# A change to a kernel

A Trainium2 kernel in raw Bass. Each change is traced through the code before it is run; then its result is given, and at the end why.

## The inputs

From the reference program:

~~~python
kernel_name = 'mk_recurrent_d1_jaxref_r4_e15d0d'
_drawn_inputs = setup_inputs
def setup_inputs(seed: int=0):
    np.random.seed(seed)
    _w = jnp.asarray
    def _L0_attn_setup():
        import jax, jax.numpy as jnp
        import numpy as np
        import math
        N_EMBD = 256
        N_HEAD = 16
        HEAD_DIM = N_EMBD // N_HEAD
        BLOCK_SIZE = 512
        ROPE_BASE = 10000.0
        B, T = (4, 512)
        def _rope_cache(n_pos):
            theta = 1.0 / ROPE_BASE ** (jnp.arange(0, HEAD_DIM, 2, dtype=jnp.float32) / HEAD_DIM)
            idx_theta = jnp.arange(n_pos, dtype=jnp.float32)[:, None] * theta[None, :]
            return (jnp.cos(idx_theta), jnp.sin(idx_theta))
        def _apply_rope(x):
            cos, sin = _rope_cache(x.shape[1])
            cos = cos[None, :, None, :]
            sin = sin[None, :, None, :]
            xs = x.reshape(*x.shape[:-1], HEAD_DIM // 2, 2)
            x0, x1 = (xs[..., 0], xs[..., 1])
            out = jnp.stack([x0 * cos - x1 * sin, x1 * cos + x0 * sin], axis=-1)
            return out.reshape(x.shape)
        key = jax.random.key(seed)
        ks = jax.random.split(key, 5)
        x = jax.random.normal(ks[0], (B, T, N_EMBD), dtype=jnp.float32)
        s1 = 1.0 / math.sqrt(N_EMBD)
        W_attn = jax.random.uniform(ks[1], (N_EMBD, 3 * N_EMBD), jnp.float32, -s1, s1)
        b_attn = jax.random.uniform(ks[2], (3 * N_EMBD,), jnp.float32, -s1, s1)
        W_proj = jax.random.uniform(ks[3], (N_EMBD, N_EMBD), jnp.float32, -s1, s1)
        b_proj = jax.random.uniform(ks[4], (N_EMBD,), jnp.float32, -s1, s1)
        return {'x': x, 'W_attn': W_attn, 'b_attn': b_attn, 'W_proj': W_proj, 'b_proj': b_proj}
    _L0_attn_in = _L0_attn_setup()
    def _L0_ffn_setup():
        import jax, jax.numpy as jnp
        import numpy as np
        DIM = 256
        HIDDEN = 768
        SCALE = 1.0 / 127.0
        def _dequant(w_int, dtype):
            return w_int.astype(dtype) * jnp.asarray(SCALE, dtype)
        key = jax.random.key(seed)
        k_x, k_g, k_u, k_d = jax.random.split(key, 4)
        x = jax.random.normal(k_x, (4, 512, DIM), dtype=jnp.float32)
        w_gate = jax.random.randint(k_g, (HIDDEN, DIM), -127, 128, dtype=jnp.int32)
        w_up = jax.random.randint(k_u, (HIDDEN, DIM), -127, 128, dtype=jnp.int32)
        w_down = jax.random.randint(k_d, (DIM, HIDDEN), -127, 128, dtype=jnp.int32)
        return {'x': x, 'w_gate': w_gate, 'w_up': w_up, 'w_down': w_down}
    _L0_ffn_in = _L0_ffn_setup()
    _d = {'L0_attn_x': _L0_attn_in['x'], 'L0_attn_W_attn': _L0_attn_in['W_attn'], 'L0_attn_b_attn': _L0_attn_in['b_attn'], 'L0_attn_W_proj': _L0_attn_in['W_proj'], 'L0_attn_b_proj': _L0_attn_in['b_proj'], 'L0_ffn_w_gate': _L0_ffn_in['w_gate'], 'L0_ffn_w_up': _L0_ffn_in['w_up'], 'L0_ffn_w_down': _L0_ffn_in['w_down']}
    _x0 = _d['L0_attn_x']
    _d['L0_attn_x'] = jax.random.normal(jax.random.fold_in(jax.random.key(seed), 1), (8, 1024, 256), dtype=_x0.dtype)
    del _x0
    return _d
def setup_inputs(seed=0):
    import zlib
    import numpy as np
    out = dict(_drawn_inputs(seed))
    spreads = {}
    factors = {}
    for name, (base, spread) in spreads.items():
        noise = np.random.default_rng([zlib.crc32(name.encode()), seed]).standard_normal(out[name].shape)
        drawn = base * np.exp(spread * noise) if base else spread * noise
        out[name] = jnp.asarray(drawn.astype(out[name].dtype))
    for name, factor in factors.items():
        out[name] = (out[name] * factor).astype(out[name].dtype)
    return out
~~~

## The kernel

This version passes the check below. Parts that the changes do not touch are left out, as marked.

~~~python
import numpy as np
import concourse.bass as bass
from concourse import mybir
from contextlib import ExitStack
B, T, C, H, D, HID = 8, 1024, 256, 16, 16, 768
P = 128
TT = T // P
GROUPS, GH = 4, 4
STEPS = 9
MIXED = 2
CH = 512
PARTS = 3
MROW = PARTS * D
LOW_ROW = (2, 1)
TROW = MROW
MAXROW = TROW + TT
FAR = 65504.0
SIDE = 64
LEAD = 12
NST, NRING, NSET = 3, 4, 3
# ... lines 21 to 31 left out
def width(qc, kb):
    return (qc + 1) * CH - max(qc * CH, kb * P)
def placed(n):
    found, at = [], 0
    for qc, kb in BLOCKS[n]:
        found.append((qc, kb, at))
        at += width(qc, kb)
    assert at == CH
    return found
# ... lines 41 to 44 left out
def item_segments():
# ... lines 46 to 48 left out
    found = {}
    for n, kinds in enumerate(ITEMS):
        for half, kind in enumerate(kinds):
            c, p = rest[kind].pop(0)
            found[n, half] = {"A": [(4 * c + 2, c * CH, 3 * P, p), (4 * c, c * CH, P, p)],
                              "B": [(4 * c + 1, c * CH, 2 * P, k) for k in range(2)],
                              "E": [(4 * c + 3, c * CH, 4 * P, p)],
                              "F": [(c, 0, CH, p)]}[kind]
    assert not any(rest.values())
    return found
SEGMENTS = item_segments()
TASKS = {
    0: [("DN", 1, 2), ("YS", 3, 0), ("YS", 3, 1)],
    1: [("XC", 0), ("UPG", 0, 0)],
    2: [("V", 0, 1), ("LNS", 0)],
    3: [("XC", 1), ("YG", 1), ("DN", 1, 3)],
    4: [("YR", 1), ("LNS", 1), ("UPG", 0, 1), ("UPU", 0, 0)],
    5: [("LNS", 2), ("UPU", 0, 1), ("YB", 1), ("YC", 1), ("V", 1, 1), ("LNS", 3)],
    6: [("LNR",), ("V", 1, 0)],
    7: [("UPG", 0, 2), ("YN", 1, 0), ("MT", 1), ("YS", 0, 0), ("YN", 1, 1)],
    8: [("UPU", 0, 2)],
    9: [("LNA", 1), ("UPG", 0, 3)],
    10: [("UPU", 0, 3), ("LNA", 2)],
    11: [("LNA", 5), ("UPG", 0, 4)],
    12: [("FP", 0)],
    13: [("UPU", 0, 4)],
    14: [("YS", 0, 1), ("UPG", 0, 5), ("UPU", 0, 5)],
    15: [("LNA", 6), ("LNA", 3), ("FP", 1), ("LNA", 7), ("FP", 2), ("LNA", 4), ("LNA", 0)],
    16: [("UPG", 1, 0), ("MT", 2)],
    17: [("YS", 1, 0), ("TX", 0, 1), ("TX", 0, 0), ("TX", 1, 1), ("UPG", 1, 1)],
# ... lines 79 to 82 left out
    22: [("YR", 0), ("UPU", 1, 0), ("UPU", 1, 1)],
    23: [("UPG", 1, 2)],
    24: [("YB", 0), ("QK", 1, 1, 0), ("YC", 0), ("UPU", 1, 2)],
    25: [("FP", 3), ("MT", 3)],
    26: [("UPG", 1, 3), ("UPU", 1, 3)],
    27: [("YS", 2, 0), ("YN", 0, 0), ("UPG", 1, 4)],
    28: [("YS", 2, 1), ("UPU", 1, 4)],
    29: [("UPG", 1, 5)],
    30: [("YN", 0, 1), ("UPU", 1, 5)],
# ... lines 92 to 97 left out
SLOTS = GROUPS * STEPS
PRO_LN = [("LNS", p) for p in range(4)] + [("LNR",)] + [("LNA", tt) for tt in range(TT)]
FRONT = sorted([e for e, found in SEGMENTS.items() if all(t < 4 for t, _, _, _ in found)],
               key=lambda e: any(p for _, _, _, p in SEGMENTS[e]))
# ... lines 102 to 107 left out
def beside(items, tasks, each):
    found = []
    while items or tasks:
        found += tasks[:1] + items[:each]
        items, tasks = items[each:], tasks[1:]
    return found
# ... lines 114 to 123 left out
END_FROM = 16
END_TASKS = {
    9: [("YT", 0, 0)],
    15: [("YT", 1, 0), ("YT", 0, 1)],
    16: [("MT", 2), ("UPG", 1, 0)],
    17: [("FP", 3)],
    18: [("DN", 0, 0)],
    19: [("UPG", 1, 1), ("DN", 0, 1), ("YT", 1, 1), ("DN", 0, 2)],
    20: [("DN", 0, 3)],
    21: [("UPU", 1, 0)],
    22: [("UPU", 1, 1)],
    24: [("UPU", 1, 2)],
    25: [("UPG", 1, 2), ("UPG", 1, 3), ("UPU", 1, 3), ("MT", 3), ("UPG", 1, 4), ("UPU", 1, 4)],
    26: [("YT", 2, 0), ("UPG", 1, 5), ("UPU", 1, 5)],
# ... lines 138 to 144 left out
    return task[0] in ("LNS", "LNR", "LNA", "TX", "QK") or task[0] == "YS" and task[1] < 3 \
        or task[0] in PAIR and task[1] == 0 or task in (("V", 0, 0), ("MT", 0))
# ... lines 147 to 149 left out
def tasks_at(kind, slot):
    found = [] if kind == "last" and slot >= END_FROM else TASKS.get(slot, [])
    found = found + END_TASKS.get(slot, []) * (kind == "last")
    return [t for t in found if not (kind == "first" and of_last(t)) and not (kind == "last" and of_next(t))]
def has_max(kind, slot):
    return kind != "last" or slot + LEAD < SLOTS
LAG = {
    "scalar": {"TX": 0, "QD": 0, "QK": 0, "UPG": 0, "UPU": 0, "V": 0, "DN": 0, "FT": 0, "FP": 0, "MT": 0},
    "vector": {"TX": 0, "QK": 0, "UPG": 0, "DN": 0, "FT": 0, "YT": 0, "LNS": 0, "BP": 0, "YR": 1},
    "gpsimd": {"LNR": 2, "LNA": 0, "XC": 1, "UPU": 2, "HI": 4, "LO": 4, "FP": 2, "FP_G": 2, "FP_X": 4, "YN": 1, "YH": 1, "YL": 2},
    "sync": {"QK": 2, "MT": 0, "FP": 5, "YS": 0, "YG": 0, "YB": 0, "YC": 1},
}
PART_OF = {"HI": "UPU", "LO": "UPU", "FP_G": "FP", "FP_X": "FP", "YH": "YN", "YL": "YN"}
def parts_at(engine, kind, slot, half):
    found = []
    for name, late in sorted(LAG[engine].items(), key=lambda item: -item[1]):
        at = 2 * slot + half - late
        if at >= 0 and at % 2 == 0:
            found += [(name,) + t[1:] for t in tasks_at(kind, at // 2) if t[0] == PART_OF.get(name, name)]
    return found
def parts_of(engine, tasks):
    return [(name,) + t[1:] for t in tasks for name in LAG[engine] if t[0] == PART_OF.get(name, name)]
for _lags in LAG.values():
    for _slot, _tasks in list(TASKS.items()) + list(END_TASKS.items()):
        for _t in _tasks:
            for _name, _late in _lags.items():
                assert _t[0] != PART_OF.get(_name, _name) or 2 * _slot + _late < 2 * SLOTS, _t
# ... lines 177 to 180 left out
def names_of(kind, t):
    if t[0] == "MX":
        return (0, 1)
    return () if t[0] in ("LNS", "LNR", "LNA", "XC", "YS") + PAIR else ("",)
ORDER = {"pro": PRO, "epi": EPI}
for _kind in ("first", "mid", "last"):
    ORDER[_kind] = [t for slot in range(SLOTS)
                    for t in maxima_at(_kind, slot, 0) + tasks_at(_kind, slot) + maxima_at(_kind, slot, 1)]
class Tally:
    def __init__(self, events):
        self.seen = {k: [e for t in ORDER[k] for e in events(k, t)] for k in ORDER}
        n = {k: len(v) for k, v in self.seen.items()}
        self.base = {"pro": 0, "first": n["pro"], "mid": n["pro"] + n["first"]}
        self.each = n["mid"]
        self.base["last"] = self.base["mid"] + (B - 2) * self.each
        self.base["epi"] = self.base["last"] + n["last"]
    def at(self, kind, i, event):
        k = self.base[kind] + self.seen[kind].index(event) + 1
        return k + (i - 1) * self.each if kind == "mid" else k
def bank_uses():
    of = {}
    for kind in ORDER:
        n = 0
        for t in ORDER[kind]:
            for name in names_of(kind, t):
                of[kind, t, name] = n % NRING
                n += 1
    return of
BANK = bank_uses()
HID_SCALE = 0.25 * OUT_UNIT * QSCALE ** 3
NEWTON = 3
SCALE_STEPS = 14
RSTD_STEPS = 2 + 4 * NEWTON
LN_EACH = 2 * TT + RSTD_STEPS
USES = [Tally(lambda k, t, b=b: [(t, name) for name in names_of(k, t) if BANK[k, t, name] == b])
# ... lines 216 to 221 stand in the diff
def last_max(kind, i, t):
    u = 0 if kind == "pro" else t[1] or GROUPS
    return kind, i, [e for e in ORDER[kind] if e[0] == "MX" and max_of(kind, 0, e[1])[0] == u][-1]
def tanh_before(kind, i, task):
    k = BY["UPG+DN"].seen[kind].index(task) - 2
    if k >= 0:
        return kind, i, BY["UPG+DN"].seen[kind][k]
    before = body_before(kind, i)
    return None if before == ("pro", 0) else before + (BY["UPG+DN"].seen[before[0]][k],)
def th_buffer(kind, task):
    return BY["UPG+DN"].seen[kind].index(task) % 2
def pair_unit(i, g):
    return 4 * (i - (g == GROUPS - 1)) + g
def pairs_before(i, kt):
    return 2 * (i - kt) + kt
def pair_units(i, kt):
    return 4 * (i - kt) + 2 * kt + 2
def pair_number(i, kt, qc):
    return 4 * (i - kt) + 2 * kt + qc + 1
def turned(kind, task):
    return kind == "epi" or task[-1] == "end"
def own_batch(i, task):
    return i if task[-1] == "end" else i - 1
def mt_before(kind, i, task):
    g = task[1]
    if g != 1:
        return kind, i, ("MT", (g - 1) % GROUPS)
    return body_before(kind, i) + (("MT", 0),)
def ln_number(kind, i):
# ... lines 251 to 260 left out
def build_program(nc, x, w_attn, b_attn, w_proj, b_proj, w_gate_t, w_up_t, w_down_t, rope_cos, rope_sin, out):
# ... lines 262 to 265 left out
    parts_dram = nc.dram_tensor("parts_scratch", (2, 2, P, PARTS, T), fp16).ap()
    x_tiles = x.rearrange("b (t p) c -> b p t c", p=P)
    out_tiles = out.rearrange("b (t p) c -> b p t c", p=P)
    with ExitStack() as ctx:
        def sb(name, shape, dt):
            return ctx.enter_context(nc.sbuf_tensor(name, shape, dt))
        def sem(name):
            return ctx.enter_context(nc.semaphore(name))
        w16 = sb("w16", [P, 2, 2, 3 * C], fp16)
        w_pr = sb("w_pr", [P, 2, C], fp32)
        w_ga = sb("w_ga", [P, 2, HID], bf16)
        w_up = sb("w_up", [P, 2, HID], bf16)
        w_dn = sb("w_dn", [P, HID // P, C], bf16)
        b_four = sb("b_four", [4, P], fp32)
        cos_four = sb("cos_four", [4, SIDE], fp32)
        sin_four = sb("sin_four", [4, SIDE], fp32)
        b_tmp = sb("b_tmp", [4, 4, SIDE], fp32)
# ... lines 283 to 296 left out
        tri = sb("tri", [P, CH], fp32)
        parts = sb("parts", [P, 2, 2, T], fp16)
        xn = sb("xn", [P, TT, C], fp32)
        xh = sb("xh", [P, 2, T], fp16)
        xl = sb("xl", [P, 2, T], fp16)
        xh1 = sb("xh1", [P, 2, CH], fp16)
        xl1 = sb("xl1", [P, 2, CH], fp16)
# ... lines 304 to 306 left out
        pexp = sb("pexp", [P, NSET * GH, CH], fp32)
        yT = sb("yT", [P, 2, CH], fp32)
        yn = sb("yn", [P, TT, C], fp32)
        yp, rb = (yn[:, 4 * k:4 * k + 4, :].rearrange("p (q t) c -> p q (t c)", q=2) for k in range(2))
        ynT = sb("ynT", [P, 2, 2, 2, CH], fp16)
# ... lines 312 to 319 left out
        hT = sb("hT", [P, 2, HID // P, CH], fp16)
        th = sb("th", [P, 2, CH], fp32)
        ga = sb("ga", [P, 2, CH], fp32)
        ups = sb("ups", [P, 2, CH], fp32)
        hf = sb("hf", [P, 2, CH], fp32)
# ... lines 325 to 345 left out
        high_of = [th[:, u, 0:CH // 2].bitcast(fp16) for u in range(2)]
        bv_wide = ga[:, 0, 0:2 * P].rearrange("p (k n) -> p k n", k=2)
        st = ctx.enter_context(nc.psum_tensor("st", [P, NST, CH], fp32))
        ring = ctx.enter_context(nc.psum_tensor("ring", [P, NRING, CH], fp32))
        acc = ctx.enter_context(nc.psum_tensor("acc", [P, CH], fp32))
        x_in = sem("x_in")
        x_first = [sem(f"x_first{h}") for h in range(2)]
        w_in = {n: sem("w_in_" + n) for n in ("attn", "rope", "bias", "proj", "gate", "up", "down", "bias_v", "rest",
                                              "bias_two", "rope_four")}
        w_ready = sem("w_ready")
        w_high = sem("w_high")
        w_low = sem("w_low")
        w_chain = sem("w_chain")
        b_chain = sem("b_chain")
        b_turned = sem("b_turned")
        b_spread = sem("b_spread")
        b_dir_chain = sem("b_dir_chain")
        pick_ready = sem("pick_ready")
        low_chain = sem("low_chain")
        wide_high = sem("wide_high")
        wide_low = sem("wide_low")
        warm_ready = sem("warm_ready")
        qd_high = sem("qd_high")
        kc_in = sem("kc_in")
        kr_in = sem("kr_in")
        sub_done = sem("sub_done")
        bv_ready = sem("bv_ready")
        pr_high = sem("pr_high")
        pr_low = sem("pr_low")
        yt_high = sem("yt_high")
        bp_chain = sem("bp_chain")
        const_ready = sem("const_ready")
# ... lines 378 to 383 stand in the diff
        ring_free = [sem(f"ring_free{b}") for b in range(NRING)]
        qk_high = sem("qk_high")
        k_const = sem("k_const")
        scale_chain = sem("scale_chain")
        wmax_turned = sem("wmax_turned")
        nb_ready = sem("nb_ready")
        parts_out = [sem("q_parts_out"), sem("k_parts_out")]
        stack_in = [sem(f"stack_in{g}") for g in range(GROUPS)]
        mp_chain = sem("mp_chain")
        mrow_in = [sem(f"mrow_in{g}") for g in range(GROUPS)]
        st_ready = sem("st_ready")
        exp_done = sem("exp_done")
        tri_done = sem("tri_done")
        tri_ready = sem("tri_ready")
        pv_done = sem("pv_done")
        acc_out = sem("acc_out")
        yrec_ready = sem("yrec_ready")
        y_moved = [sem(f"y_moved{q}") for q in range(2)]
        sums_in = sem("sums_in")
        inv_ready = sem("inv_ready")
        inv_out = sem("inv_out")
        rb_in = sem("rb_in")
        y_scaled = sem("y_scaled")
        y_high = sem("y_high")
        y_low = sem("y_low")
        const0 = sem("const0")
        th_ready = sem("th_ready")
        h_full = sem("h_full")
        h_high = sem("h_high")
        h_low = sem("h_low")
# ... lines 414 to 422 left out
        def turn(eng, we, wo, cos, sin, tmp, chain, base=0, scale=None):
            for dst, a, b in ((tmp[0], we, cos), (tmp[1], wo, sin), (tmp[2], wo, cos), (tmp[3], we, sin)):
                if scale is None:
                    last = eng.tensor_tensor(dst, a, b, ALU.mult)
                else:
                    last = eng.scalar_tensor_tensor(out=dst, in0=a, scalar=scale, in1=b, op0=ALU.mult, op1=ALU.mult)
            last.then_inc(chain, 1)
# ... lines 430 to 432 left out
        def wide(part, which, kt, cols):
            rows = w_wide[:, part, which, kt, :, :].rearrange("p q (a n) -> p (q a) n", a=2)[:, :, 0:MROW]
            return (rows.rearrange("p q (d r) -> p q d r", r=PARTS),
# ... lines 436 to 459 left out
        def bank(kind, task, name=""):
            return BANK[kind, task, name]
        def use(kind, i, task, name=""):
            return USES[bank(kind, task, name)].at(kind, i, (task, name))
        def wait_ready(eng, kind, i, task, name=""):
            eng.wait_ge(ring_ready[bank(kind, task, name)], use(kind, i, task, name))
        def wait_done(eng, kind, i, task, name=""):
            eng.wait_ge(ring_free[bank(kind, task, name)], use(kind, i, task, name))
        def load_stack(eng, pause, i, g, which, stores):
# ... lines 469 to 472 left out
            rows = parts_dram[g // 2, which, 64 * (g % 2):64 * (g % 2) + 64, :, :]
            sides = rows.rearrange("(p a d) r n -> a (d r) p n", a=2, d=D)
            for a in range(2):
                eng.dma_start(stack[SIDE * a:SIDE * a + MROW, g, :, :], sides[a]).then_inc(stack_in[g], 16)
        def rows_of_maxima(eng, g, sides):
            for a in sides:
                for part in range(2):
                    row = SIDE * a + MAXROW + part
                    first = 2 * TT * (2 * a + part)
                    eng.dma_start(q_st[row:row + 1, g, :, :].rearrange("o p (t n) -> o (p t) n", t=TT),
                                  mT[first:first + 2 * TT, :]).then_inc(mrow_in[g], 16)
        def run(engine, body, prologue, epilogue):
            prologue()
            body("first", 0)
            for i in range(1, B - 1):
                body("mid", i)
            body("last", B - 1)
# ... lines 490 to 497 left out
        def _(sp):
# ... lines 499 to 522 left out
            def lasting_rows(g0, g1, done):
                for stack, source, n in ((q_st, q_rows, TT), (k_st, k_rows, TT + 2)):
                    for a in range(2):
                        row = SIDE * a + TROW
# ... lines 527 to 534 left out
            def store_out(kind, i, t):
                tp = t[1]
                buf = tp % 2
                if kind == "epi":
# ... lines 539 to 544 left out
            def move_y(i, g, qc):
# ... lines 546 to 551 left out
                sp.dma_start(sums_dram[GH * (g % 2):GH * (g % 2) + GH, qc * CH:qc * CH + CH], yT[D:P:32, qc, :]).then_inc(y_moved[qc], 16)
# ... lines 553 to 571 left out
            def task(kind, i, t):
                if t[0] == "YS":
                    move_y(i, *t[1:])
                if t[0] == "YG":
                    gather_sums(i, *t[1:])
                if t[0] == "YB":
                    store_inverse(i, *t[1:])
                if t[0] == "YC":
                    spread_inverse(i, *t[1:])
                if t[0] == "QK":
                    _, hf_, which, c = t
                    if t == [u for u in BY["QK"].seen[kind] if u[1:3] == (hf_, which)][-1]:
                        store_parts(kind, i, hf_, which)
                        if hf_ == 0 and t == [u for u in BY["QK"].seen[kind] if u[1] == 0][-1]:
                            for g in range(2):
                                load_stacks(i + 1, g, 2 * i + 3)
                if t[0] == "MT":
                    store_maxima(kind, i, t[1])
                if t[0] == "FP":
                    store_out(kind, i, t)
                    if kind == "last" and t == ("FP", 3):
                        load_xo(i, 0)
                        load_xo(i, 1)
                    if t[1] < 2:
                        load_xo(own_batch(i, t), t[1] + 2)
            def prologue():
# ... lines 598 to 601 left out
                sp.dma_start(cos_four[:, :], rope_cos[0:1, :].rearrange("o (t n) -> (o t) n", n=SIDE))\
                    .then_inc(w_in["rope_four"], 16)
                sp.dma_start(sin_four[:, :], rope_sin[0:1, :].rearrange("o (t n) -> (o t) n", n=SIDE))\
# ... lines 605 to 629 left out
            def body(kind, i):
                for slot in range(SLOTS):
                    for half in range(2):
                        if half == 0 and slot == 0:
                            load_stacks(i, 2, 2 * i + 2)
                            if kind != "last":
# ... lines 636 to 638 left out
                            if kind != "first":
# ... lines 640 to 645 left out
            def epilogue():
                for t in parts_of("sync", EPI):
                    task("epi", B, t)
# ... lines 649 to 652 left out
        def _(pe):
            def take(kind, i, task, name=""):
                b = bank(kind, task, name)
                wait(pe, ring_free[b], use(kind, i, task, name) - 1)
                return ring[:, b, :], ring_ready[b]
            def scores(i, g, n, p):
# ... lines 659 to 662 left out
                for qc, kb, at in placed(n):
                    w = width(qc, kb)
                    q0 = (qc + 1) * CH - w
                    for a in range(2):
# ... lines 667 to 669 left out
                        rows = slice(SIDE * a, SIDE * a + MAXROW + 2)
                        mm = nc.tensor.matmul(st[:, (GH * n + 2 * p + a) % NST, at:at + w],
                                              k_st[rows, g, p, kb * P:(kb + 1) * P],
                                              q_st[rows, g, p, q0:q0 + w], start=True, stop=True)
                        if at + w == CH:
                            mm.then_inc(st_ready, 1)
            def maxima(kind, i, slot, half):
                _, g, s = max_of(kind, i, slot)
                t_ring = ("MX", slot, half)
                found = SEGMENTS[s, half]
                if (s, half) == (0, 0) and (kind, g) != ("pro", 0):
                    batch_of = 0 if kind == "pro" else i + (slot + LEAD) // SLOTS
# ... lines 682 to 686 left out
                for k, (t, k0, w, p) in enumerate(found):
                    for a in range(2):
                        if k == 0:
                            dst, ready = take(kind, i, t_ring, a)
                        else:
                            b = bank(kind, t_ring, a)
                            dst, ready = ring[:, b, :], ring_ready[b]
                        rows = slice(SIDE * a, SIDE * a + (MROW if whole else MAXROW))
                        mm = nc.tensor.matmul(dst[:, at:at + w], q_st[rows, g, p, t * P:(t + 1) * P],
                                              k_st[rows, g, p, k0:k0 + w], start=k == 0,
                                              stop=k == len(found) - 1)
                        if k == len(found) - 1:
                            mm.then_inc(ready, 1)
                    at += w
            def values(i, g, n):
# ... lines 702 to 708 left out
                found = value_blocks(n)
                for k, (m, block_) in enumerate(found):
                    qc, kb, at = placed(m)[block_]
                    w = width(qc, kb)
                    for j in range(GH):
                        mm = nc.tensor.matmul(acc[32 * j:32 * j + D + 1, CH - w:CH], v_pad[:, kb, GH * g + j, :],
                                              pexp[:, GH * (m % NSET) + j, at:at + w],
                                              start=k == 0 and n in (0, MIXED + 1),
                                              stop=k == len(found) - 1 and n in (MIXED, STEPS - 1))
                mm.then_inc(pv_done, 1)
            def products(dst, pairs):
                for k, (left, right) in enumerate(pairs):
                    mm = nc.tensor.matmul(dst, left, right, start=k == 0, stop=k == len(pairs) - 1)
                return mm
            def task(kind, i, t):
                if t[0] == "TX":
                    _, kt, c = t
                    pe.wait_ge(xn_ready, BY["LNA"].at(kind, i, [u for u in BY["LNA"].seen[kind] if u[1] // 4 == c][-1]))
                    dst, ready = take(kind, i, t)
                    for tt in range(4):
                        mm = nc.tensor.transpose(dst[:, tt * P:(tt + 1) * P],
                                                 xn[:, 4 * c + tt, kt * P:(kt + 1) * P], ident[:, :])
                    mm.then_inc(ready, 1)
                if t[0] == "QK":
                    _, hf_, which, c = t
# ... lines 734 to 736 left out
                    dst, ready = take(kind, i, t)
                    cols = slice(which * C + hf_ * P, which * C + hf_ * P + P)
                    toks = slice(c * CH, (c + 1) * CH)
                    products(dst, [pair for kt in range(2)
                                   for pair in ((w16[:, 0, kt, cols], xh[:, kt, toks]), (w16[:, 0, kt, cols], xl[:, kt, toks]),
                                                (w16[:, 1, kt, cols], xh[:, kt, toks]))]).then_inc(ready, 1)
                if t[0] == "QD":
                    _, which, p, c = t
                    for kt in range(2):
                        wait_done(pe, kind, i, ("TX", kt, c))
                    dst, ready = take(kind, i, t)
                    toks = slice(c * CH, (c + 1) * CH)
                    high, low_ = ([w_wide[:, part, which, kt, p, :] for kt in range(2)] for part in range(2))
                    products(dst, [pair for kt in range(2)
                                   for pair in ((high[kt], xh[:, kt, toks]), (high[kt], xl[:, kt, toks]),
                                                (low_[kt], xh[:, kt, toks]))]).then_inc(ready, 1)
                if t[0] == "V":
                    _, hf_, tq = t
                    dst, ready = take(kind, i, t)
                    cols = slice(2 * C + hf_ * P, 2 * C + hf_ * P + P)
                    for tt in range(4):
                        toks = slice((4 * tq + tt) * P, (4 * tq + tt + 1) * P)
                        mm = products(dst[:, tt * P:(tt + 1) * P],
                                      [pair for kt in range(2)
                                       for pair in ((xh[:, kt, toks], w16[:, 0, kt, cols]),
                                                    (xh[:, kt, toks], w16[:, 1, kt, cols]),
                                                    (xl[:, kt, toks], w16[:, 0, kt, cols]))])
                    mm.then_inc(ready, 1)
                if t[0] in ("UPG", "UPU"):
                    _, c, m = t
                    w = w_ga if t[0] == "UPG" else w_up
                    if t == ("UPG", 1, 0):
                        pe.wait_ge(xc_done, 2 * (i + 1))
                    dst, ready = take(kind, i, t)
                    high, low = (xh1, xl1) if c else (xh, xl)
                    products(dst, [(w[:, kt, m * P:(m + 1) * P], xpart[:, kt, 0:CH])
                                   for kt in range(2) for xpart in (high, low)]).then_inc(ready, 1)
                if t[0] == "DN":
                    c, tt = t[1:3]
                    if tt == 0:
                        pe.wait_ge(h_low, BY["UPU"].at(kind, i, ("UPU", c, HID // P - 1)))
                    dst, ready = take(kind, i, t)
                    products(dst[:, 0:C], [(hT[:, low, m, tt * P:(tt + 1) * P], w_dn[:, m, :])
                                           for m in range(HID // P) for low in range(2)]).then_inc(ready, 1)
                if t[0] == "YT":
                    _, yg, qc = t
                    pe.wait_ge(acc_out, 2 * (4 * (B - 1) + yg) + qc + 1)
                    dst, ready = take(kind, i, t)
                    for tt in range(4):
                        mm = nc.tensor.transpose(dst[:, tt * P:(tt + 1) * P], yT[:, qc, tt * P:(tt + 1) * P],
                                                 ident[:, :])
                    mm.then_inc(ready, 1)
                if t[0] == "FT":
# ... lines 790 to 794 left out
                    dst, ready = take(kind, i, t)
                    for kt in range(2):
                        for t2 in range(2):
                            mm = nc.tensor.transpose(dst[:, kt * 2 * P + t2 * P:kt * 2 * P + (t2 + 1) * P],
                                                     yn[:, 2 * tp + t2, kt * P:(kt + 1) * P], ident[:, :])
                    mm.then_inc(ready, 1)
                if t[0] == "FP":
                    tp = t[1]
                    if turned(kind, t):
                        wait_done(pe, kind, i, ("FT",) + t[1:])
                    else:
                        pe.wait_ge(y_low, pair_number(i, 1, tp // 2))
                    dst, ready = take(kind, i, t)
                    for t2 in range(2):
                        first = 2 * P * (tp % 2) + t2 * P
                        toks = slice(first, first + P)
                        mm = products(dst[:, t2 * C:(t2 + 1) * C],
                                      [pair for kt in range(2)
                                       for pair in ((ynT[:, tp // 2, 0, kt, toks], w_pr16[:, 0, kt, :]),
                                                    (ynT[:, tp // 2, 0, kt, toks], w_pr16[:, 1, kt, :]),
                                                    (ynT[:, tp // 2, 1, kt, toks], w_pr16[:, 0, kt, :]))])
                    mm.then_inc(ready, 1)
                if t[0] == "MT":
                    pe.wait_ge(mp_chain, 3 * BY["MT"].at(kind, i, t))
                    dst, ready = take(kind, i, t)
                    nc.tensor.transpose(dst[0:2 * GH * TT, :].bitcast(fp16)[:, 0:P],
                                        mx_p[:, :, :, :, :].rearrange("p a s j t -> p (a s j t)"), ident16[:, :])\
                        .then_inc(ready, 1)
                if t[0] == "BP":
                    pe.wait_ge(bv_ready, 1)
                    pe.wait_ge(w_in["proj"], 16)
                    dst, ready = take(kind, i, t)
# ... lines 827 to 832 stand in the diff
                nc.tensor.transpose(st[0:4, 0, 0:P], w_top[:, :], ident[:, :]).then_inc(wmax_turned, 1)
                pe.wait_ge(scale_chain, 6)
                pe.wait_ge(ones_ready, 1)
                nc.tensor.matmul(st[:, 1, 0:4], ones4[:, :], diag4[:, :], start=True, stop=True)\
                    .then_inc(wmax_turned, 1)
                pe.wait_ge(b_turned, 1)
                nc.tensor.transpose(st[:, 2, 0:4], b_four[:, :], ident[0:4, 0:4]).then_inc(b_spread, 1)
                pe.wait_ge(pick_ready, 2)
                pe.wait_ge(b_dir_chain, 1)
                for p in range(2):
                    mm = nc.tensor.matmul(st[:, 1, 8 + 2 * p:10 + 2 * p], pick[:, p, :],
                                          b_qk[:, :].rearrange("p (w h) -> p w h", h=2)[:, :, 0], start=True, stop=True)
                mm.then_inc(b_spread, 1)
                for t in PRO_IN:
                    task("pro", 0, t)
                for t in PRO_QD:
                    pe.wait_ge(wide_high, 2 * t[1] + 2)
                    pe.wait_ge(wide_low, 2 * t[1] + 2)
                    task("pro", 0, t)
                for t in PRO_MX:
                    if t == ("MX",) + FRONT[0]:
                        pe.wait_ge(sub_done, SUBS.index(("QD", 1, 0, 0)) + 1)
                    if t == ("MX",) + FRONT[2]:
                        pe.wait_ge(sub_done, SUBS.index(("QD", 1, 1, 0)) + 1)
                    if t == ("MX",) + BACK[0]:
                        pe.wait_ge(sub_done, SUBS.index(("QD", 1, 1, 1)) + 1)
                    if t == ("V", 0, 0):
                        pe.wait_ge(w_high, 3)
                        pe.wait_ge(w_low, 3)
                    if t[0] == "MX":
                        maxima("pro", 0, t[1], t[2])
                    else:
                        task("pro", 0, t)
                pe.wait_ge(w_ready, 3)
                pe.wait_ge(pr_low, 1)
                wait_done(pe, "pro", 0, ("V", 0, 0))
            def body(kind, i):
                for slot in range(SLOTS):
                    g, n = divmod(slot, STEPS)
                    for half in range(2):
                        scores(i, g, n, half)
# ... lines 874 to 881 stand in the diff
                            values(i - 1, GROUPS - 1, STEPS - 1)
            def epilogue():
                values(B - 1, GROUPS - 1, STEPS - 1)
                for t in EPI:
                    task("epi", B, t)
            run(pe, body, prologue, epilogue)
        @block.scalar
        def _(act):
            def exps(i, g, n, p):
                step = STEPS * (4 * i + g) + n
                if p == 0:
                    wait(act, pv_done, step - NSET + 1 + (n == MIXED + NSET))
                for j in (2 * p, 2 * p + 1):
                    act.wait_ge(st_ready, GH * step + j + 1)
                    nc.scalar.activation(pexp[:, GH * (n % NSET) + j, :], st[:, (GH * n + j) % NST, :], ACT.Exp,
                                         scale=1.0 / (QK_SCALE * np.sqrt(D))).then_inc(exp_done, 1)
            def copy_acc(i, g, qc):
                act.wait_ge(pv_done, STEPS * (4 * i + g) + (MIXED + 1 if qc == 0 else STEPS))
                if i < B - 1 or g == 0:
                    wait(act, y_moved[qc], 16 * (GH + 1) * (4 * i + g))
                nc.scalar.activation(yT[:, qc, :], acc[:, :], ACT.Copy).then_inc(acc_out, 1)
            def wait_th(kind, i, t):
                before = tanh_before(kind, i, t)
                if before:
                    wait_done(act, *before)
            def task(kind, i, t):
                b = bank(kind, t)
                src = ring[:, b, :]
                wait_ready(act, kind, i, t)
                if t[0] == "TX":
                    _, kt, c = t
                    if kind != "pro" and c == 1:
                        act.wait_ge(xc_done, 2 * (i + 1))
                    nc.scalar.activation(xh[:, kt, c * CH:(c + 1) * CH], src, ACT.Copy).then_inc(xh_ready, 1)
                if t[0] == "QD":
                    _, which, p, c = t
# ... lines 918 to 923 left out
                if t[0] == "QK":
                    _, hf_, which, c = t
# ... lines 926 to 928 left out
                    nc.scalar.activation(parts[:, which, 0, c * CH:(c + 1) * CH], src, ACT.Identity, bias=bias)\
# ... lines 930 to 934 left out
                if t[0] == "V":
                    _, hf_, tq = t
# ... lines 937 to 939 left out
                if t[0] == "UPG":
# ... lines 941 to 943 left out
                if t[0] == "UPU":
                    wait(act, h_full, BY["UPU"].at(kind, i, t) - 2)
# ... lines 946 to 950 left out
                if t[0] == "FT":
                    toks = slice(2 * P * (t[1] % 2), 2 * P * (t[1] % 2) + 2 * P)
# ... lines 953 to 963 left out
            def prologue():
# ... lines 965 to 974 left out
                for which in range(2):
                    cols = slice(which * C, which * C + C)
                    act.wait_ge(w_chain, 2 * which + 2)
                    nc.scalar.activation(w16[:, 0, :, cols], w_qkv[:, :, cols], ACT.Copy).then_inc(w_high, 1)
                    for kt in range(2):
                        dst, four = wide(0, which, kt, w_qkv[:, kt, which * C:which * C + SIDE])
                        nc.scalar.activation(dst, four, ACT.Copy).then_inc(wide_high, 1)
# ... lines 982 to 999 left out
            def body(kind, i):
                for slot in range(SLOTS):
                    g, n = divmod(slot, STEPS)
                    for half in range(2):
                        exps(i, g, n, half)
                        if half == 0 and n == 1 and (g > 0 or kind != "first"):
# ... lines 1006 to 1010 left out
            def epilogue():
                copy_acc(B - 1, GROUPS - 1, 1)
                for t in parts_of("scalar", EPI):
                    if t[0] != "FP":
                        task("epi", B, t)
            run(act, body, prologue, epilogue)
        @block.vector
        def _(dve):
            def max_take(kind, i, slot, half):
                _, g, s = max_of(kind, i, slot)
                t_ring = ("MX", slot, half)
                par = g % 2
                found = SEGMENTS[s, half]
                if (kind, t_ring) == ("pro", ("MX",) + FRONT[0]):
                    dve.wait_ge(tri_ready, 1)
                for a in range(2):
# ... lines 1027 to 1029 left out
                    for t, k0, w, p in found:
                        dst = mx_b[:, par, a, p, t - 4:t - 3] if k0 else mx_a[:, par, a, p, t:t + 1]
                        src = ring[:, b, at:at + w]
                        if k0 + w == (t + 1) * P:
                            top_ = nc.vector.tensor_tensor_reduce(
                                out=src, in0=src, in1=tri[:, CH - w:CH], scale=1.0, scalar=NEG,
                                op0=ALU.add, op1=ALU.max, accum_out=dst)
                        else:
                            top_ = nc.vector.reduce_max(dst, src, AX.X)
# ... lines 1039 to 1066 left out
            def task(kind, i, t):
# ... lines 1068 to 1075 left out
                if t[0] == "TX":
                    _, kt, c = t
                    cols = slice(c * CH, (c + 1) * CH)
                    dve.wait_ge(xh_ready, BY["TX"].at(kind, i, t))
                    nc.vector.tensor_tensor(xl[:, kt, cols], src, xh[:, kt, cols], ALU.subtract)\
                        .then_inc(ring_free[b], 1)
                if t[0] == "QK":
                    _, hf_, which, c = t
                    dve.wait_ge(qk_high, BY["QK"].at(kind, i, t))
                    part = parts[:, which, :, c * CH:(c + 1) * CH]
# ... lines 1086 to 1089 left out
                if t[0] == "UPG":
                    dve.wait_ge(th_ready, BY["UPG+DN"].at(kind, i, t))
                    wait(dve, h_full, BY["UPG"].at(kind, i, t) - 2)
                    nc.vector.scalar_tensor_tensor(out=ga[:, t[2] % 2, :], in0=th[:, th_buffer(kind, t), :], scalar=1.0,
                                                   in1=src, op0=ALU.add, op1=ALU.mult).then_inc(ring_free[b], 1)
                if t[0] == "DN":
                    c, tt = t[1:3]
                    dve.wait_ge(th_ready, BY["UPG+DN"].at(kind, i, t))
                    if kind != "first" and tt == 0:
# ... lines 1099 to 1102 left out
                if t[0] == "FT":
                    dve.wait_ge(yt_high, BY["FT"].at(kind, i, t))
                    toks = slice(2 * P * (t[1] % 2), 2 * P * (t[1] % 2) + 2 * P)
                    nc.vector.tensor_tensor(ynT[:, t[1] // 2, 1, :, toks], src.rearrange("p (k n) -> p k n", k=2),
                                            ynT[:, t[1] // 2, 0, :, toks], ALU.subtract).then_inc(ring_free[b], 1)
                if t[0] == "YT":
                    _, yg, qc = t
# ... lines 1110 to 1181 left out
            def weights_low(which):
                cols = slice(which * C, which * C + C)
# ... lines 1184 to 1190 left out
            def prologue():
# ... lines 1192 to 1238 left out
                for t in PRO_QD + PRO_MX:
# ... lines 1240 to 1245 left out
                    elif t[0] not in ("QD", "QK"):
# ... lines 1247 to 1251 left out
            def body(kind, i):
                for slot in range(SLOTS):
                    for half in range(2):
                        for m in maxima_at(kind, slot, half):
                            max_take(kind, i, m[1], m[2])
                        if half == 0 and slot + 1 < SLOTS:
                            for t in tasks_at(kind, slot + 1):
# ... lines 1259 to 1262 left out
            def finish(t):
                tp = t[1]
                k = BY["FP"].at("epi", B, t)
                b = bank("epi", t)
# ... lines 1267 to 1269 left out
                wait_ready(dve, "epi", B, t)
# ... lines 1271 to 1282 left out
            def epilogue():
                for t in parts_of("vector", EPI):
                    task("epi", B, t)
# ... lines 1286 to 1290 left out
        def _(pool):
# ... lines 1292 to 1298 left out
            def task(kind, i, t):
# ... lines 1300 to 1305 left out
                if t[0] == "XC":
                    if kind != "first":
                        wait_ready(pool, *body_before(kind, i), ("UPU", 1, HID // P - 1))
# ... lines 1309 to 1311 left out
                    dst, src = ((xh1, xh), (xl1, xl))[t[1]]
                    nc.gpsimd.tensor_copy(dst[:, :, :], src[:, :, CH:T]).then_inc(xc_done, 1)
                if t[0] == "UPU":
                    _, c, m = t
                    k = BY["UPU"].at(kind, i, t)
                    u = m % 2
                    wait_done(pool, kind, i, ("UPG", c, m))
# ... lines 1319 to 1321 left out
                if t[0] == "HI":
                    _, c, m = t
                    pool.wait_ge(h_full, BY["UPU"].at(kind, i, ("UPU", c, m)))
                    nc.gpsimd.tensor_copy(hT[:, 0, m, :], hf[:, m % 2, :]).then_inc(h_high, 1)
                if t[0] == "LO":
                    _, c, m = t
                    pool.wait_ge(h_high, BY["UPU"].at(kind, i, ("UPU", c, m)))
                    nc.gpsimd.tensor_tensor(hT[:, 1, m, :], hf[:, m % 2, :], hT[:, 0, m, :], ALU.subtract)\
                        .then_inc(h_low, 1)
                if t[0] in ("YN", "YH", "YL"):
                    _, kt, qc = t
# ... lines 1333 to 1368 left out
            def prologue():
# ... lines 1370 to 1379 left out
                pool.memset(w_wide[:, :, :, :, :, :].rearrange("p s w k q (a n) -> p (s w k q a) n", a=2)[:, :, MROW:SIDE], 0.0)
# ... lines 1381 to 1387 left out
                for which in range(2):
                    m = low_at[:, which, :].rearrange("p (a d) -> p a d", d=D)
                    pool.affine_select(out=m, in_=m, compare_op=ALU.not_equal, fill=1.0, base=-LOW_ROW[which],
                                       pattern=[[-SIDE, 2], [-PARTS, D]], channel_multiplier=1).then_inc(pick_ready, 1)
# ... lines 1392 to 1407 left out
                pool.affine_select(out=tri[:, CH - P:CH], in_=tri[:, CH - P:CH], compare_op=ALU.is_ge, fill=NEG,
# ... lines 1409 to 1412 left out
                for which in range(2):
                    pool.wait_ge(w_low, which + 1)
                    for kt in range(2):
                        dst, four = wide(1, which, kt, w16[:, 1, kt, which * C:which * C + SIDE])
                        nc.gpsimd.tensor_copy(dst, four).then_inc(wide_low, 1)
                def sub(t):
                    k = SUBS.index(t)
                    wait_done(pool, "pro", 0, t)
                    if t[0] == "QD":
                        _, which, p, c = t
                        nc.gpsimd.tensor_tensor((q_st, k_st)[which][:, 0, p, c * CH:(c + 1) * CH], full_of[k % 2],
                                                high_of[k % 2], ALU.subtract).then_inc(sub_done, 1)
                    else:
                        _, hf_, which, c = t
                        part = parts[:, which, :, c * CH:(c + 1) * CH]
# ... lines 1428 to 1432 left out
                for name, w in (("gate", w_ga), ("up", w_up), ("down", w_dn)):
# ... lines 1434 to 1440 left out
            def body(kind, i):
                for slot in range(SLOTS):
                    for half in range(2):
                        if half == 0 and (slot > 0 or kind != "first"):
                            before = slot - 1 if slot else SLOTS - 1
# ... lines 1446 to 1455 left out
def kernel(**inputs):
# ... lines 1457 to 1477 left out
    for name, a in arrays.items():
        a = np.ascontiguousarray(a)
        maps[f"in_{name}"] = a
        args.append(nc.dram_tensor(f"in_{name}", a.shape, _mybir.dt.from_np(a.dtype), kind="ExternalInput").ap())
# ... lines 1482 to 1486 left out
~~~

## The check

Each version is built for the chip and then run in the instruction-level simulator with its race detector on. The run must end, and the outputs must be finite and agree with the reference within bounds. A version can fail by a data race, a semaphore race, a deadlock, NaN or inf, wrong values, a read of memory that it has not written, or a refusal by the build. The simulator fills memory that was never written with NaN and refuses most reads of bytes that still belong to an earlier tile. The race detector takes semaphore waits and drains, with what follows from them, as order. Queue order serves between TensorE's matmuls and transposes, except in the row-tile case below; on another engine it does not order a compute instruction's write after an earlier compute instruction's read, whatever the distance. It also counts as data races, when nothing orders them, two engines on one PSUM bank and 32-partition quadrant, reads included; two matmuls from different row tiles of one tiling mode into one bank and quadrant; and two Pool instructions in which different Q7 cores both read or both write the same 16 partitions, the cores being counted from each operand's start partition. A wait on an engine's compute instruction covers its earlier compute instructions. Most reads of SBUF or PSUM bytes last written under another tensor's name are refused, padding included.

## Change 1, to the kernel above

~~~diff
--- before.py
+++ after.py
@@ -216,6 +216,19 @@
         for b in range(NRING)]
 BY = {name: Tally(lambda k, t, name=name: [t] if t[0] in name.split("+") else [])
       for name in ("TX", "QD", "QK", "UPG+DN", "UPG", "UPU", "LNA", "YT", "FT", "FP", "MT")}
+def second_twins():
+    of = {"pro": [], "epi": []}
+    for kind in ("first", "mid", "last"):
+        of[kind] = []
+        for slot in range(SLOTS):
+            found = [t for t in tasks_at(kind, slot) if names_of(kind, t)]
+            for n in range(1, len(found)):
+                both = found[n - 1:n + 1]
+                if all(t[0] in ("UPG", "UPU") for t in both) and both[0] not in of[kind]:
+                    of[kind].append(both[1])
+    return of
+SECOND = second_twins()
+TWINS = Tally(lambda k, t: [t] if t in SECOND[k] else [])
 def body_before(kind, i):
     return {"pro": None, "first": ("pro", 0), "mid": ("first", 0) if i == 1 else ("mid", i - 1), "last": ("mid", B - 2),
             "epi": ("last", B - 1)}[kind]
@@ -378,6 +391,7 @@
         ones_ready = sem("ones_ready")
         ln_chain = sem("ln_chain")
         xn_ready = sem("xn_ready")
+        twin_half = sem("twin_half")
         xh_ready = sem("xh_ready")
         xc_done = sem("xc_done")
         ring_ready = [sem(f"ring_ready{b}") for b in range(NRING)]
@@ -827,6 +841,36 @@
                     for kt in range(2):
                         mm = nc.tensor.matmul(dst[:, 0:C], bv_wide[:, kt, :], w_pr[:, kt, :], start=kt == 0, stop=kt == 1)
                     mm.then_inc(ready, 1)
+            def twins(kind, i, both):
+                found = []
+                for t in both:
+                    _, c, m = t
+                    if t == ("UPG", 1, 0):
+                        pe.wait_ge(xc_done, 2 * (i + 1))
+                    dst, ready = take(kind, i, t)
+                    w = w_ga if t[0] == "UPG" else w_up
+                    found.append((dst, ready, [(w[:, kt, m * P:(m + 1) * P], xpart[:, kt, 0:CH])
+                                               for kt in range(2) for xpart in ((xh1, xl1) if c else (xh, xl))]))
+                n = TWINS.at(kind, i, both[1])
+                for turn_ in range(2):
+                    if turn_:
+                        pe.wait_ge(twin_half, 2 * n)
+                    for k in range(4):
+                        for a, (dst, ready, pairs) in enumerate(found):
+                            rows = slice(SIDE * (a ^ turn_), SIDE * (a ^ turn_) + SIDE)
+                            left, right = pairs[k]
+                            mm = nc.tensor.matmul(dst, left[rows], right[rows], start=(turn_, k) == (0, 0),
+                                                  stop=(turn_, k) == (1, 3))
+                            if (turn_, k) == (0, 3):
+                                mm.then_inc(twin_half, 1)
+                            if (turn_, k) == (1, 3):
+                                mm.then_inc(ready, 1)
+            def tasks(kind, i, found):
+                for n, t in enumerate(found):
+                    if t in TWINS.seen[kind]:
+                        twins(kind, i, (found[n - 1], t))
+                    elif found[n + 1:n + 2] == [] or found[n + 1] not in TWINS.seen[kind]:
+                        task(kind, i, t)
             def prologue():
                 pe.wait_ge(const_ready, 1)
                 pe.wait_ge(scale_chain, 3)
@@ -874,8 +918,7 @@
                         for m in maxima_at(kind, slot, half):
                             maxima(kind, i, m[1], m[2])
                         if half == 0:
-                            for t in tasks_at(kind, slot):
-                                task(kind, i, t)
+                            tasks(kind, i, [t for t in tasks_at(kind, slot) if names_of(kind, t)])
                         elif slot > 0:
                             values(i, *divmod(slot - 1, STEPS))
                         elif kind != "first":
~~~

### Trace

1. Hunks in order.
 - `second_twins`, `SECOND`, `TWINS`: host tables of adjacent UPG/UPU tasks in one slot, with a running pair number.
 - `twin_half`: one new semaphore.
 - `twins`: two tasks at once, into two ring banks, on 64-row slices of `w_ga`/`w_up` and `xh`/`xl`/`xh1`/`xl1`, in two turns of 4 x 2 matmuls. `tasks`: a dispatcher.
 - PE body: calls `tasks` on the tasks that have ring names, in place of the `task` loop.

2. Which pairs form? Mid: slot 4 (UPG 0 1, UPU 0 0), 14 (UPG 0 5, UPU 0 5), 22 (UPU 1 0, UPU 1 1), 26 (UPG 1 3, UPU 1 3). All 24 UPG/UPU tasks of a mid body appear in printed slots, so the unprinted slots of `TASKS` add none: 4 pairs. Last: slots 4 and 14, and from `END_TASKS` slot 25 (UPG 1 2, UPG 1 3), then (UPG 1 4, UPU 1 4), and slot 26 (UPG 1 5, UPU 1 5).

3. Is a task dropped or run twice in slot 25 of last? The list is UPG12, UPG13, UPU13, MT3, UPG14, UPU14. `both[0] not in of[kind]` stops UPU13 from pairing with UPG13. In `tasks`, UPG12 is skipped because its successor is a second, UPG13 runs the pair, UPU13 runs alone (MT3 follows), MT3 runs, UPG14 is skipped, and UPU14 runs the pair. Each runs once, in the old order.

4. The filter `if names_of(kind, t)` removes LNS, LNR, LNA, XC, YS and the `PAIR` kinds. Every PE branch calls `take`, which needs a `BANK` entry, and that exists only for tasks with names. No PE work is removed.

5. Semaphore values. Each pair increments `twin_half` twice, on `(turn_, k) == (0, 3)` for a = 0 and 1. `n = TWINS.at(...)` is 1-based and counts in `ORDER`, the order PE follows; pro and epi contribute none. The first pair waits for 2, the fourth for 8, the fifth (batch 1, slot 4) for 10. `base` for last is the first batch's pairs plus 6 mid batches' pairs, continuing the sequence. Can another increment meet the wait? The next pair's increments are issued after this wait on the same queue, so 2n needs all 2n earlier ones. No other semaphore use is added.

6. Two row tiles in one bank? In turn 0, bank A gets rows 0:64 (`a ^ turn_` = 0) and bank B rows 64:128; in turn 1 they swap. The Trainium skill's PSUM page says writes from different row tiles of one mode into one bank and quadrant collide, and software must order them. Within a turn the banks differ: consecutive uses k and k+1 lie in different banks of the four. Between turns stands `pe.wait_ge(twin_half, 2 * n)`, whose increments sit on the last matmul of each row tile, so they fire at completion. That wait covers the earlier three of each tile.

7. Do other row-tiled matmuls meet these banks? `maxima` writes ring banks with 56-row or 48-row operands at 0 or 64. Each later use of a bank begins with `take`, waiting on `ring_free`; the reader that frees it waited on `ring_ready`, incremented by that bank's last maxima matmul. `scores` uses `st` and `values` uses `acc`, other tensors. Closed by `wait(pe, ring_free[b], use(...) - 1)`.

8. Accumulation flags. `start` is true only at (0, 0), once per destination, over the full 128 partitions and 512 columns. Later matmuls add. The start in bank B clears only bank B's bits. Bank A sums rows 0:64 of four products, then rows 64:128; B the reverse. Four products of 128 rows result, equal to `products` except for fp32 order. `stop` is at (1, 3).

9. Operands: `left[rows]` is 64 x 128, `right[rows]` 64 x 512, starting at partition 0 or 64, both operands alike. The output is one bank. bf16 against fp16 was already the pairing in `products`. Legal; `scores` already addresses the same side starts.

10. Early `take`: can the wait for t2's bank block t1 in a cycle? t2 at use k+1 needs use k-3 freed. In mid slots 4, 14, 22 and 26 the pair is the first named work after half 0's maxima (k-2, k-1), so k-3 is a maxima bank of the previous slot's half 1. DVE frees it in its own maxima step, before t1's consumers.

11. Last, slot 25, deserves a separate trace, because scalar takes parts by name (`LAG` order: all UPG before UPU). Let UPG12 be use k: UPG13 k+1, UPU13 k+2, MT3 k+3, UPG14 k+4, UPU14 k+5. The new order makes UPG14 await the bank of UPG13. DVE frees UPG13 after its tanh and after `h_full` two behind (UPU11, slot 22). Neither awaits UPG14. Scalar reaches UPG14 before UPU13, but UPG14 needs only UPG12's and UPG13's banks. For the first pair, k-3 is a slot 23 maxima bank.

12. Slot 26 of last: YT takes k+6 (UPU13's bank), UPG15 k+7 (MT3's), UPU15 k+8 (UPG14's). UPG14's free on DVE awaits `h_full` for UPU12, which Pool computes from UPG12 and UPU12. No arrow leads to UPG15. The scalar tanh buffer for UPG14 awaits UPG12 freed, also earlier. No cycle on the printed lines; parts of the DVE and Pool bodies are left out.

13. Consumers' meaning of `ring_ready`: the increment is on (1, 3), a = 0 then a = 1, each the last write of its bank. Turn 0 of that bank finished before the internal wait. Order A before B is as before.

14. Overwrites of the operands. XC awaits `("UPU", 1, HID // P - 1)` ready. It is the last c = 1 matmul in both mid (slot 30, alone) and last (slot 26, second of its pair), so its completion covers earlier reads. Scalar rewrites `xh` after a TX at slot 17 is ready, an instruction later than the slot 14 pair. UPG 1 0 is never paired, and its `xc_done` wait stays in `task`, ahead of every c = 1 pair.

15. Names and space: `turn_` leaves the function `turn` alone; `second_twins` uses names defined above it. No SBUF or PSUM is added, and one semaphore is within the 256 on the core, of which some are reserved.

16. No fault follows. The riskiest access is turn 1's accumulation into the bank that the other row tile has just written; `pe.wait_ge(twin_half, 2 * n)` closes it. The second risk, the earlier bank take, shows no cycle. The forecast is a pass, with residual doubt over the omitted lines.

Verdict before the run: it passes the check (chance of passing: 86 in 100).

### Result

The version passed the check. It also gave the right result on a Trainium2 chip.

## Why change 1 passed

A near version failed with a data race:

~~~text
PsumBankConflict: PSUM bank conflict (core 0): PE WRITE(ring) and the earlier PE WRITE(ring) both use PSUM bank 3, partitions 0-31, and nothing orders them: the earlier instruction is PE instruction #311 and engine PE is only synchronized with PE instructions through #294. PSUM collision: two Tensor Engine matmuls from different row tiles (stationary operands at SBUF partitions 0 and 64, tiling mode 64x128) write the same PSUM bank quadrant (partitions 0-127 and 0-127) without ordering. The PE array runs different row tiles of one tiling mode concurrently; on trn2 this is NRT error 1004 (PSUM_COLLISION) at 4 or more fp32 columns per matmul and silently wrong sums at 1-2 columns.
[cut]
~~~

From that version to this one:

~~~diff
--- before.py
+++ after.py
@@ -217,4 +217,17 @@
 BY = {name: Tally(lambda k, t, name=name: [t] if t[0] in name.split("+") else [])
       for name in ("TX", "QD", "QK", "UPG+DN", "UPG", "UPU", "LNA", "YT", "FT", "FP", "MT")}
+def second_twins():
+    of = {"pro": [], "epi": []}
+    for kind in ("first", "mid", "last"):
+        of[kind] = []
+        for slot in range(SLOTS):
+            found = [t for t in tasks_at(kind, slot) if names_of(kind, t)]
+            for n in range(1, len(found)):
+                both = found[n - 1:n + 1]
+                if all(t[0] in ("UPG", "UPU") for t in both) and both[0] not in of[kind]:
+                    of[kind].append(both[1])
+    return of
+SECOND = second_twins()
+TWINS = Tally(lambda k, t: [t] if t in SECOND[k] else [])
 def body_before(kind, i):
     return {"pro": None, "first": ("pro", 0), "mid": ("first", 0) if i == 1 else ("mid", i - 1), "last": ("mid", B - 2),
@@ -379,4 +392,5 @@
         ln_chain = sem("ln_chain")
         xn_ready = sem("xn_ready")
+        twin_half = sem("twin_half")
         xh_ready = sem("xh_ready")
         xc_done = sem("xc_done")
@@ -838,5 +852,8 @@
                     found.append((dst, ready, [(w[:, kt, m * P:(m + 1) * P], xpart[:, kt, 0:CH])
                                                for kt in range(2) for xpart in ((xh1, xl1) if c else (xh, xl))]))
+                n = TWINS.at(kind, i, both[1])
                 for turn_ in range(2):
+                    if turn_:
+                        pe.wait_ge(twin_half, 2 * n)
                     for k in range(4):
                         for a, (dst, ready, pairs) in enumerate(found):
@@ -845,14 +862,14 @@
                             mm = nc.tensor.matmul(dst, left[rows], right[rows], start=(turn_, k) == (0, 0),
                                                   stop=(turn_, k) == (1, 3))
+                            if (turn_, k) == (0, 3):
+                                mm.then_inc(twin_half, 1)
                             if (turn_, k) == (1, 3):
                                 mm.then_inc(ready, 1)
             def tasks(kind, i, found):
-                while found:
-                    if len(found) > 1 and all(t[0] in ("UPG", "UPU") for t in found[:2]):
-                        twins(kind, i, found[:2])
-                        found = found[2:]
-                    else:
-                        task(kind, i, found[0])
-                        found = found[1:]
+                for n, t in enumerate(found):
+                    if t in TWINS.seen[kind]:
+                        twins(kind, i, (found[n - 1], t))
+                    elif found[n + 1:n + 2] == [] or found[n + 1] not in TWINS.seen[kind]:
+                        task(kind, i, t)
             def prologue():
                 pe.wait_ge(const_ready, 1)
~~~

The weak point is the change of turn in `twins`. `a ^ turn_` first sends a bank the products of rows 0:64 or 64:128, and then sends the same bank the other side's. Those are two row tiles of one tiling mode. TensorE queue order does not keep them apart, and the skill's PSUM page calls such overlap a collision.

What holds it is `pe.wait_ge(twin_half, 2 * n)`. It is fed by `mm.then_inc(twin_half, 1)` on the last turn 0 matmul of each side. Each pair adds two and `n` counts pairs from 1, so the wait passes only when both tiles have completed. Within a turn the two sides write different banks, because `take` hands out consecutive ring uses.

The near version had the same two turns without the semaphore, increments or wait. Its message reports two `ring` writes to bank 3 from stationary partitions 0 and 64, mode 64x128. The earlier is PE #311, with PE synchronized only through #294. These are likely a turn 0 and a turn 1 matmul of one pair; the message does not name the tasks. The deciding rule stands in the skill, the checker's description and the message.

The rewritten `tasks` and `second_twins` supply the pair number; by the printed lists they form the same pairs.

The trace in hindsight. The forecast was right. Step 6 decided it, with step 5's count behind it: the near version fails at the change of turn, the place that step closes. 

Recounted: four pairs in a mid batch, five in the last; the first four pairs wait for 2 to 8 and the next batch's first for 10. The `k-3` bank is a maxima bank in mid, and a slot 23 maxima bank before the last batch's slot 25.

Steps 10 to 12 rested partly on left-out DVE, scalar and Pool lines. The run settles their doubt about a bank cycle for the built program.

To carry over. When a contraction is split over row tiles of one tiling mode that accumulate into one PSUM bank and quadrant, check for a completion wait, with a count that every pair raises in full, or an explicit drain between one tile's last matmul and the other's first; PE queue order does not serve there.
